# A change to a kernel

A Trainium2 kernel in raw Bass. Each change is traced through the code before it is run; then its result is given, and at the end why.

## The inputs

From the reference program:

~~~python
kernel_name = 'mk_seq_postln_d1_jaxref_r4_27f0d5'
~~~

The reference program's inputs, by name, type and shape:

~~~text
L0_attn_x: float32 [4, 2048, 256]
L0_attn_wq: float32 [256, 256]
L0_attn_wk: float32 [256, 256]
L0_attn_wv: float32 [256, 256]
L0_attn_wo: float32 [256, 256]
L0_ffn_r1_w: float32 [128, 262]
L0_ffn_r1_b: float32 [128]
L0_ffn_r2_w: float32 [32, 128]
L0_ffn_w_up: float32 [32, 1024, 256]
L0_ffn_w_down: float32 [32, 256, 512]
L0_ffn_a_up: float32 [16, 256, 256]
L0_ffn_a_down: float32 [16, 256, 128]
~~~

## The kernel

This version passes the check below. Parts that the changes do not touch are left out, as marked.

~~~python
from contextlib import ExitStack
import numpy as np
import concourse.bass as bass
from concourse import mybir
P = 128
HEADS = 4
HD = 64
D = 256
HID = 128
NSTAT = 6
E = 32
TOPK = 2
# ... lines 13 to 17 left out
SPARSE_EPS = 1e-6
# ... lines 19 to 28 left out
AX = mybir.AxisListType
# ... lines 30 to 33 left out
def wait(eng, semaphore, value, passed):
    eng.wait_ge(semaphore, value)
    if not isinstance(value, int):
# ... lines 37 to 45 stand in the diff
    (("qt", 1),),
    (("qt_read", 1), ("kt", 1)),
# ... lines 48 to 50 left out
    (("x1t_read", 2), ("wo", 1), ("hidden", 2)),
    (("hidden_read", 2), ("wo_read", 1), ("ln", 1), ("xt", -1)),
# ... lines 53 to 58 stand in the diff
    for b in range(NB):
        long = list(reversed(range(4, NT)))
        fill = [(b - 1, t) for t in (3, 2, 1, 0)] if b else []
        for n, t in enumerate(long):
# ... lines 63 to 68 left out
def attention_slots(NB, NT):
    order = tile_order(NB, NT)
    count = len(order)
    units = [(m, h) for m in range(count) for h in range(HEADS)]
    banks = [order[m][1] // 4 + 1 for m, _ in units]
    chunks = [(u, c) for u, n in enumerate(banks) for c in range(n)]
    start = [sum(banks[:HEADS * m]) for m in range(count + 1)]
    total = len(chunks)
    products, done = [[] for _ in range(total + 2)], 0
# ... lines 78 to 82 left out
    span = [(start[m], start[m + 1]) for m in range(count)] + [(total, total + 2)] * 2
    m = 0
    while m < count - 1:
        if order[m][1] < 4 <= order[m + 1][1]:
            half = (start[m] + start[m + 2]) // 2
            span[m], span[m + 1] = (start[m], half), (half, start[m + 2])
            m += 1
        m += 1
    projected = NT + 4
    early, late = ([[] for _ in range(total + 3)] for _ in range(2))
    at, made = 0, {}
    late[0].append(("xt", projected))
    for s in range(count + 2):
# ... lines 96 to 99 left out
        for r, steps in enumerate(ROUNDS):
# ... lines 101 to 103 left out
            at = min(max(at, lo + offset), total + 2)
            for k, back in steps:
                of = s - back
                if k.removesuffix("_read") in PROJECTION:
                    of += projected
                    if not projected <= of < NB * NT:
                        continue
                elif not 0 <= of < count:
# ... lines 112 to 125 stand in the diff
    FIRST = NT + 4
    assert FIRST % 2 == 0 and COUNT % 4 == 0
    def slot(b, t):
        return NT + t if t < 4 and b % 2 else t
    projected = [(n // NT, n % NT) if n < FIRST else
                 (order[n - FIRST][0] + (2 if order[n - FIRST][1] < 4 else 1), order[n - FIRST][1])
# ... lines 132 to 137 stand in the diff
    nth = [owner[:g].count(owner[g]) for g in range(CHUNKS)]
    copies = [owner.count(e) for e in range(2)]
    def keys(g):
        u, c = chunks[g]
        return c * CH, min((c + 1) * CH, (order[units[u][0]][1] + 1) * P)
    def key_cols(g):
        u, c = chunks[g]
        lo, hi = keys(g)
        at = slot(order[units[u][0]][0], 4 * c) * P
# ... lines 147 to 158 left out
    with ExitStack() as ctx:
        def sb(name, shape, dt=F32):
            return ctx.enter_context(nc.sbuf_tensor(name, shape, dt))
        def sem(name):
            return ctx.enter_context(nc.semaphore(name))
        s_ps = ctx.enter_context(nc.psum_tensor("scores_ps", [P, AHEAD, CH], F32))
        t_ps = ctx.enter_context(nc.psum_tensor("probs_t_ps", [P, 2, CH], F32))
        o_ps = ctx.enter_context(nc.psum_tensor("out_ps", [P, HEADS, HD], F32))
        m_ps = ctx.enter_context(nc.psum_tensor("misc_ps", [P, CH], F32))
# ... lines 168 to 182 left out
        products = sb("products", [P, 4, 8, HD // 2])
# ... lines 184 to 188 left out
        y = sb("y", [P, D])
        x1 = sb("x1", [P, 2, D + NSTAT])
# ... lines 191 to 198 stand in the diff
        rstd = sb("rstd", [P, 1])
        powers_of = sb("powers_of", [P, 2])
# ... lines 201 to 213 stand in the diff
        qk_proj, qk_copied, rope_mul, roped_ready = sem("qk_proj"), sem("qk_copied"), sem("rope_mul"), sem("roped_ready")
        roped_twice = sem("roped_twice")
# ... lines 216 to 226 left out
        abs_ready, moments_ready, stats_ready = sem("abs_ready"), sem("moments_ready"), sem("stats_ready")
# ... lines 228 to 234 stand in the diff
        def first_tiles(eng, body):
# ... lines 236 to 240 left out
        def _(sp):
            sp.dma_start(w_raw[:, 0:W_O], dram["w_qkv"]).then_inc(weights_loaded, 16)
            def load_xt(n, r, tile, used):
                if used is not None:
                    wait(sp, xt_split, used, sp_passed)
                sp.dma_start(x_t[:, r], dram["x_t"][tile]).then_inc(xt_loaded[r], 16)
            for t in range(2):
                load_xt(t, t, t, None)
            sp.dma_start(cos_sin[:], dram["cos_sin"]).then_inc(weights_loaded, 16)
# ... lines 250 to 255 stand in the diff
            def row(m):
                b, t = order[m]
                return (b * NT + t) * P
            def store(m):
                r = m % 2
# ... lines 261 to 272 stand in the diff
                    b, t = projected[n]
                    load_xt(n, n % 2, b * NT + t, n - 1)
                if m >= 2:
                    sp.wait_ge(resid_done, ONE + m - 1)
# ... lines 277 to 291 stand in the diff
                pe.sem_inc(semaphore, ONE)
            def three(out, parts_l, parts_r, start=True, stop=True):
                for n, (a, b) in enumerate(((0, 0), (0, 1), (1, 0))):
                    mm = pe.matmul(out, parts_l(a), parts_r(b), start=start and n == 0, stop=stop and n == 2)
                return mm
            def project(out, ring, cols):
                for c in range(2):
                    mm = three(out, lambda a: x_t_parts[:, ring, a, c, :], lambda b: w_qkv[:, b, c, cols],
                               start=c == 0, stop=c == 1)
                return mm
            def turn_heads(out, first):
                for h in range(HEADS):
                    mm = pe.transpose(out[:, h * P:(h + 1) * P],
# ... lines 305 to 329 left out
            def claim(who, semaphore, value, beside=None):
                if user[0] != beside or beside is None:
                    while reads:
                        pe.wait_ge(*reads.pop(0))
                reads.append((semaphore, value))
                user[0] = who
# ... lines 336 to 389 left out
            def step(kind, k):
# ... lines 391 to 410 left out
                elif kind == "wo":
                    claim("wo", resid_done, ONE + k + 1)
                    for c in range(2):
                        mm = three(m_ps[:, 0:D], lambda a: attn_t[:, a, c, :], lambda b: w_o[:, b, c, :],
                                   start=c == 0, stop=c == 1)
                    mm.then_inc(wo_done, 1)
                elif kind == "x1t":
# ... lines 418 to 421 left out
                    pe.transpose(m_ps[0:NSTAT, 2 * P:3 * P], x1[:, k % 2, D:D + NSTAT], ident[:]).then_inc(x1_turned, 1)
                elif kind == "hidden" and k % 2:
                    claim("hidden", hid_copied, ONE + k // 2 + 1, beside="wo")
                    out = m_ps[:, D:2 * D]
                    for c in range(2):
                        three(out, lambda a: w_r1[:, a, c, :], lambda b: x1_t[:, b, c].rearrange("p a b -> p (a b)"),
# ... lines 428 to 433 stand in the diff
            while reads:
                pe.wait_ge(*reads.pop(0))
        @block.scalar
        def _(act):
            for semaphore in (exp_done, hid_copied, qk_copied, v_copied, q_copied, probs_copied[1]):
                act.sem_inc(semaphore, ONE)
            def upper_xt(n, r, loaded, start=False):
                act.wait_ge(xt_loaded[r], loaded)
                if not start:
                    act.wait_ge(v_proj, n - 1)
                act.copy(x_t_parts[:, r, 0], x_t[:, r]).then_inc(xt_upper, 1)
# ... lines 445 to 497 left out
            def copy(g):
                lo, hi = keys(g)
                act.wait_ge(probs_turned, ONE + g + 1)
                act.wait_ge(values_done, ONE + max(g - PT_RING + 1, 0))
                act.copy(probs_t[:, g % PT_RING, 0:hi - lo], t_ps[:, g % 2, 0:hi - lo]).then_inc(probs_copied[1], 1)
# ... lines 503 to 516 left out
            def step(kind, k):
# ... lines 518 to 531 left out
                elif kind == "ot_read":
                    act.wait_ge(attn_turned, ONE + k + 1)
                    if FIRST + k < COUNT:
                        act.wait_ge(v_proj, FIRST + k + 1)
                    act.copy(attn_t[:, 0].rearrange("p a b -> p (a b)"), m_ps[:, 0:D]).then_inc(attn_upper, 1)
                elif kind == "stats":
# ... lines 538 to 544 stand in the diff
                    side = k % 2
# ... lines 546 to 556 stand in the diff
            expd = [1]
            walk(main, step)
        @block.vector
        def _(dve):
            for semaphore in (attn_ready, resid_done, k_lower, probs_copied[0], sums_read, rope_mul):
                dve.sem_inc(semaphore, ONE)
# ... lines 563 to 568 stand in the diff
                dve.tensor_copy(upper, src).then_inc(weights_split, 1)
                dve.drain()
                dve.tensor_tensor(lower, src, raw(upper), ALU.subtract).then_inc(weights_split, 1)
            src = w_raw[0:NSTAT, W_R1S:W_END]
            dve.tensor_copy(w_r1s[:, 0, :], src).then_inc(weights_split, 1)
            dve.drain()
            dve.tensor_tensor(w_r1s[:, 1, :], src, raw(w_r1s[:, 0, :]), ALU.subtract).then_inc(weights_split, 1)
            def lower_k(out_ps, n, cols):
                dve.wait_ge(k_upper, n + 1)
                low = k_st[HD:P, :, cols]
                dve.tensor_tensor(low, out_ps[HD:P, :].rearrange("p (h d) -> p h d", h=HEADS), raw(low),
                                  ALU.subtract).then_inc(k_lower, 1)
# ... lines 581 to 607 left out
            def copy(g):
                lo, hi = keys(g)
                dve.wait_ge(probs_turned, ONE + g + 1)
                dve.wait_ge(values_done, ONE + max(g - PT_RING + 1, 0))
                dve.tensor_copy(probs_t[:, g % PT_RING, 0:hi - lo], t_ps[:, g % 2, 0:hi - lo])\
                   .then_inc(probs_copied[0], 1)
# ... lines 614 to 618 left out
            def step(kind, k):
# ... lines 620 to 645 left out
                elif kind == "ln":
# ... lines 647 to 650 left out
                    dve.tensor_scalar(mean_var[:, 2:3], mean_var[:, 1:2], LN_EPS, None, ALU.add).then_inc(var_ready, 1)
# ... lines 652 to 659 left out
                elif kind == "stats":
                    row = x1[:, r, 0:D]
                    dve.bn_stats(moments[:, 6:12], row)
                    dve.tensor_reduce(x1[:, r, D + 2:D + 3], row, AX.X, ALU.min)
                    dve.tensor_reduce(x1[:, r, D + 3:D + 4], row, AX.X, ALU.max)
# ... lines 665 to 671 stand in the diff
                       .then_inc(moments_ready, 1)
                elif kind == "x1t_read":
                    dve.wait_ge(x1_upper, k + 1)
                    side = r
                    dve.tensor_tensor(x1_t[:, 1, :, side], m_ps[:, 0:D].rearrange("p (a b) -> p a b", b=P),
                                      raw(x1_t[:, 0, :, side]), ALU.subtract)
                    dve.tensor_tensor(x1_ts[:, 1, side], m_ps[0:NSTAT, D:D + P], raw(x1_ts[:, 0, side]),
# ... lines 679 to 684 stand in the diff
        @block.gpsimd
        def _(pool):
# ... lines 687 to 689 left out
            wait(pool, consts_set, 6, pool_passed)
            for m in (ident, ident_b):
                pool.affine_select(out=m[:], in_=m[:], compare_op=ALU.not_equal, fill=1.0, base=0,
# ... lines 693 to 698 stand in the diff
                    .then_inc(xt_split, 1)
# ... lines 700 to 702 left out
            def split_q(m):
                pool.wait_ge(q_upper, m + 1)
                pool.tensor_tensor(q_parts[:, m % 2, 1], q_t[:, :, cols(*order[m])], raw(q_parts[:, m % 2, 0]),
                                   ALU.subtract).then_inc(q_split, 1)
# ... lines 707 to 731 left out
def rope_products(eng, cos_sin, qk, products, t):
    even, odd = (qk[:, :, :, a] for a in range(2))
    for a, (x, table) in enumerate(((even, 0), (odd, 1), (even, 1), (odd, 0))):
        f = cos_sin[:, table, t, :] if isinstance(t, int) else \
            cos_sin[:, table, bass.ds(t, 1), :].rearrange("p a b -> p (a b)")
        last = eng.tensor_tensor(products[:, a], x, f.unsqueeze(1).to_broadcast([P, 8, HD // 2]), ALU.mult)
    return last
def rope_sums(eng, products, roped):
    eng.tensor_tensor(roped[:, :, 0, :, 0], products[:, 0], products[:, 1], ALU.subtract)
    return eng.tensor_tensor(roped[:, :, 0, :, 1], products[:, 2], products[:, 3], ALU.add)
def chunk_owner(banks, c, u):
# ... lines 743 to 749 stand in the diff
    SL = slot_token.shape[2]
    COLS = E * SL
# ... lines 752 to 755 left out
    with ExitStack() as ctx:
        def sb(name, shape, dt=F32):
            return ctx.enter_context(nc.sbuf_tensor(name, shape, dt))
        def sem(name):
# ... lines 760 to 776 stand in the diff
        lane_hot = sb("lane_hot", [P, 2, LOT, P])
        lane_off = sb("lane_off", [P, 2, P])
        lane_at = sb("lane_at", [P, 2, LOT])
# ... lines 780 to 786 stand in the diff
        iota_c = sb("iota_c", [P, COLS])
# ... lines 788 to 795 left out
        base_e = sb("base_e", [P, 1])
# ... lines 797 to 806 stand in the diff
        col_ready, listed = sem("col_ready"), sem("listed")
        LISTED, ODD = 2, LOT // 2 + 1
        def at(tensor, n, width=1):
            return tensor[:].rearrange("p a b c -> p (a b c)")[:, bass.ds(n, width)]
        pool_passed, sp_passed = sem("pool_passed_b"), sem("sp_passed_b")
# ... lines 812 to 823 stand in the diff
        def _(pool):
            pool.memset(ident[:], 0.0).then_inc(cleared, 1)
            pool.memset(same_e[:], 0.0).then_inc(cleared, 1)
            pool.memset(before_g[:], 0.0).then_inc(cleared, 1)
            wait(pool, cleared, 3, pool_passed)
            pool.affine_select(out=ident[:], in_=ident[:], compare_op=ALU.not_equal, fill=1.0, base=0,
                               pattern=[[-1, P]], channel_multiplier=1).then_inc(consts, 1)
            pool.iota(iota_p[:], [[1, P]], base=0, channel_multiplier=0,
                      allow_small_or_imprecise_dtypes=True).then_inc(consts, 1)
            pool.iota(iota_c[:], [[1, COLS]], base=0, channel_multiplier=0,
                      allow_small_or_imprecise_dtypes=True).then_inc(consts, 1)
            pool.iota(rank_e[:], [[-1, E]], base=E, channel_multiplier=0,
                      allow_small_or_imprecise_dtypes=True).then_inc(consts, 1)
            pool.iota(token1[:], [[P, TG], [N, G]], base=1, channel_multiplier=1,
                      allow_small_or_imprecise_dtypes=True).then_inc(consts, 1)
            pool.iota(base_i[:], [[0, 1]], base=0, channel_multiplier=1).then_inc(consts, 1)
            n = 3
            for m, ds_ in ((same_e, range(1 - G, G)), (before_g, range(1, G))):
                for d in ds_:
                    wait(pool, cleared, n, pool_passed)
                    pool.affine_select(out=m[:], in_=m[:], compare_op=ALU.not_equal, fill=1.0, base=-d * E,
# ... lines 845 to 850 stand in the diff
                wait(pool, lane_odd, ODD + (LOT // 2) * (b - 1), pool_passed)
                pool.tensor_copy(lane_at[:, r], at(dest_lo, LOT * b, LOT)).then_inc(lane_copied, 1)
                wait(pool, lane_copied, ONE + b + 1, pool_passed)
# ... lines 854 to 858 left out
                    lanes(2 * j + r, r)
# ... lines 860 to 875 stand in the diff
                for n in range(1, LOT, 2):
                    h = n // 2 % 2
                    act.activation(lane_off[:, h], iota_p[:], ACT.Abs, scale=-1.0, bias=lane_at[:, r, n:n + 1])
                    act.drain()
                    act.activation(lane_hot[:, r, n, :], lane_off[:, h], ACT.Relu, scale=-1.0, bias=unit[:])\
                       .then_inc(lane_odd, 1)
            with act.Fori(0, LOTS // 2) as j:
                for r in range(2):
# ... lines 884 to 900 stand in the diff
                if j % 4 == 3:
                    mm.then_inc(key_turned, 1)
            pe.wait_ge(cleared, CLEARED)
            with pe.Fori(0, BITS) as i:
                pe.wait_ge(counted, i + 1)
                pe.matmul(ps[0][:, 0:2], same_r[:], cnt_r[:], start=True, stop=True).then_inc(summed, 1)
            for n, (m, c) in enumerate(((same_e, 1), (before_g, 2), (before_g, 3))):
                pe.wait_ge(counted, BITS + 1 + n)
                pe.matmul(ps[1 + n][:, 0:1], m[:], cnt[:, c:c + 1], start=True, stop=True).then_inc(summed, 1)
            pe.wait_ge(slots_ready, 1)
            for j in range(TG):
                mm = pe.transpose(ps[4 + j // 4][:, (j % 4) * P:(j % 4 + 1) * P], count[:, j * P:(j + 1) * P], ident[:])
            mm.then_inc(slots_turned, 1)
            def lists(b, r, first=False, last=False):
                pe.wait_ge(col_ready, b + 1)
                for n in range(LOT):
# ... lines 917 to 920 left out
                    mm = pe.matmul(ps[0][:, 0:2 * COLS], lane_hot[:, r, n, :], col_hot[:, r, n].rearrange("p a b -> p (a b)"),
                                   start=first and n == 0, stop=last and n == LOT - 1, skip_group_check=True)
                mm.then_inc(listed, 1)
# ... lines 924 to 929 left out
            lists(LOTS - 2, 0)
# ... lines 931 to 986 stand in the diff
                dve.wait_ge(key_turned, c + 1)
# ... lines 988 to 994 stand in the diff
            dve.tensor_copy(same_r[:], same_e[:])
            dve.tensor_scalar(cand[:].bitcast(I32), thr[:].bitcast(I32), 1 << (BITS - 1), None, ALU.bitwise_or)
            dve.drain()
            for i in range(BITS):
# ... lines 999 to 1001 left out
                dve.tensor_scalar(passed, keys_[:], cand[:], None, ALU.is_ge, ALU.add,
                                  accum_out=cnt_r[:, 0:1]).then_inc(counted, 1)
# ... lines 1004 to 1035 left out
            dve.scalar_tensor_tensor(offset[:], base_e[:], float(SL * P), ps[3][:, 0:1], ALU.mult, ALU.add)
            dve.drain()
            dve.scalar_tensor_tensor(count[:], count[:], offset[:], above[:], ALU.add, ALU.mult).then_inc(slots_ready, 1)
            dve.wait_ge(slots_turned, 1)
# ... lines 1040 to 1045 stand in the diff
                dve.tensor_reduce(dest[:, :, :, k], work[:], AX.X, ALU.add)
                dve.drain()
            dve.tensor_scalar(dest_i[:], dest[:], -1.0, None, ALU.add)
# ... lines 1049 to 1088 left out
def experts(nc, dram, T, cap, slot_token, slot_weight, w_raw, w_loaded):
    SL = slot_token.shape[2]
    slots = [min(P, cap - t * P) for t in range(SL)]
    PAIRS = INTER // P + 1
    PART = W // PAIRS
    assert W % PAIRS == 0 and SL >= 2
    with ExitStack() as ctx:
        def sb(name, shape, dt=F32):
            return ctx.enter_context(nc.sbuf_tensor(name, shape, dt))
        def sem(name):
            return ctx.enter_context(nc.semaphore(name))
        up_ps = ctx.enter_context(nc.psum_tensor("up_ps", [P, 2, 2, 512], F32))
        y_ps = ctx.enter_context(nc.psum_tensor("y_ps", [P, 2, 512], F32))
        x_ps = ctx.enter_context(nc.psum_tensor("x_ps", [P, 2, 512], F32))
        w = sb("w", [P, 2, 2, W], F32R)
        rows = sb("rows", [P, 2, SL, D])
# ... lines 1105 to 1113 left out
        cleared, ident_set = sem("rows_cleared"), sem("ident3_set")
# ... lines 1115 to 1122 left out
        pool_passed, sp_passed = sem("pool_passed_c"), sem("sp_passed_c")
# ... lines 1124 to 1309 left out
def last_norm(nc, acc, out, NTT):
    A = 4
    RING = 5
# ... lines 1313 to 1315 left out
    with ExitStack() as ctx:
        def sb(name, shape, dt=F32):
            return ctx.enter_context(nc.sbuf_tensor(name, shape, dt))
        def sem(name):
            return ctx.enter_context(nc.semaphore(name))
# ... lines 1321 to 1330 left out
        loaded = [sem(f"ln_loaded{r}") for r in range(RING)]
        stored = [sem(f"ln_stored{r}") for r in range(RING)]
        pool_passed, sp_passed = sem("pool_passed_d"), sem("sp_passed_d")
# ... lines 1334 to 1366 left out
        def _(dve):
# ... lines 1368 to 1377 left out
            def shifts(n):
                r = n % RING
                dve.wait_ge(rstd_ready, n + 1)
                dve.scalar_tensor_tensor(shift[:, r].unsqueeze(2), mean_var[:, r, :, 0:1], -1.0, rstd[:, r].unsqueeze(2),
                                         ALU.mult, ALU.mult).then_inc(shift_ready, 1)
# ... lines 1383 to 1387 left out
def build(nc, dram, out, NB, NT):
    NTT = NB * NT
    T = NTT * P
    cap = 5 * T // (4 * E)
# ... lines 1392 to 1405 stand in the diff
    theta = np.array(THETA, np.uint32).view(np.float32)
    angle = (np.arange(NT * P, dtype=np.float32)[:, None] * theta).astype(np.float64)
    tables = np.stack([np.cos(angle), np.sin(angle)]) * HD ** -0.25
    tables = tables.astype(np.float32).reshape(2, NT, P, HD // 2).transpose(2, 0, 1, 3)
# ... lines 1410 to 1413 left out
def kernel(**inputs):
# ... lines 1415 to 1418 left out
    NB, S, _ = x.shape
    NT = S // P
# ... lines 1421 to 1437 left out
    dram = {k[3:]: nc.dram_tensor(k, v.shape, F32, kind="ExternalInput").ap() for k, v in arrays.items()}
# ... lines 1439 to 1442 left out
~~~

## The check

Each version is built for the chip and then run in the instruction-level simulator with its race detector on. The run must end, and the outputs must be finite and agree with the reference within bounds. A version can fail by a data race, a semaphore race, a deadlock, NaN or inf, wrong values, a read of memory that it has not written, or a refusal by the build. The simulator fills memory that was never written with NaN and refuses most reads of bytes that still belong to an earlier tile. The race detector takes semaphore waits and drains, with what follows from them, as order. Queue order serves between TensorE's matmuls and transposes, except in the row-tile case below; on another engine it does not order a compute instruction's write after an earlier compute instruction's read, whatever the distance. It also counts as data races, when nothing orders them, two engines on one PSUM bank and 32-partition quadrant, reads included; two matmuls from different row tiles of one tiling mode into one bank and quadrant; and two Pool instructions in which different Q7 cores both read or both write the same 16 partitions, the cores being counted from each operand's start partition. A wait on an engine's compute instruction covers its earlier compute instructions. Most reads of SBUF or PSUM bytes last written under another tensor's name are refused, padding included.

## Change 1, to the kernel above

~~~diff
--- before.py
+++ after.py
@@ -37,9 +37,10 @@
         eng.sem_inc(passed, 1)
 ONE = 1
 AHEAD = 4
-PROBS_RING = 8
+PROBS_RING = 6
 PT_RING = 4
 CH = 512
+GROUP = 8
 def raw(ap):
     return ap.bitcast(F32)
 ROUNDS = (
@@ -53,6 +54,7 @@
     (("x1", 1),),
     (("stats", 1), ("dup", 0)),
 )
+ROUTER = ("logits_read", "share", "first", "first_hit", "second", "second_hit", "gates")
 PROJECTION = ("qt", "kt", "proj", "v", "rope", "xt", "dup")
 def tile_order(NB, NT):
     order = []
@@ -112,14 +114,28 @@
                     continue
                 if k.endswith("_read") and made[k[:-5], of] < at:
                     early[at].append((k, of))
+                    made[k, of] = at
                 else:
                     made[k, of] = at
                     late[at].append((k, of))
     for m in range(2, count):
         late[start[m - 1] - 2].append(("q_split", m))
-    return order, units, chunks, banks, products, early, late
-def attention(nc, dram, NB, NT):
-    order, units, chunks, banks, products_at, early, late = attention_slots(NB, NT)
+    groups = token_groups(order)
+    for j, tiles in enumerate(groups):
+        at = made["hidden_read", tiles[-1]]
+        for n, kinds in enumerate((("gelu",), (), ("logits", "logits_read"), ("chances",), ("share",), ("first",),
+                                   ("first_hit",), ("second",), ("second_hit",), ("gates",))):
+            late[min(at + 1 + n, total + 2)].extend((k, j) for k in kinds)
+    return order, units, chunks, banks, products, early, late, groups
+def token_groups(order):
+    groups = []
+    for m, (b, t) in enumerate(order):
+        if m == 0 or len(groups[-1]) == GROUP or order[m - 1][1] == 4 and t == 3:
+            groups.append([])
+        groups[-1].append(m)
+    return groups
+def attention(nc, dram, NB, NT, routed, best_w, gate):
+    order, units, chunks, banks, products_at, early, late, groups = attention_slots(NB, NT)
     CHUNKS = len(chunks)
     first_chunk = np.concatenate([[0], np.cumsum(banks)]).tolist()
     COUNT = NB * NT
@@ -132,6 +148,18 @@
                  for n in range(COUNT)]
     nth_projected = {bt: n for n, bt in enumerate(projected)}
     assert len(nth_projected) == COUNT and max(b for b, _ in projected) == NB - 1
+    group_of = {m: j for j, tiles in enumerate(groups) for m in tiles}
+    places, runs = {}, []
+    for j, tiles in enumerate(groups):
+        runs.append([])
+        for n, m in enumerate(sorted(tiles, key=lambda x: order[x])):
+            places[m] = n
+            b, t = order[m]
+            last = runs[j][-1] if runs[j] else None
+            if last and last[0] == b and last[2] == t:
+                last[2], last[4] = t + 1, n + 1
+            else:
+                runs[j].append([b, t, t + 1, n, n + 1])
     def cols(b, t):
         return slice(slot(b, t) * P, (slot(b, t) + 1) * P)
     owner = [chunk_owner(banks[u], c, u) for u, c in chunks]
@@ -191,8 +219,6 @@
         x1_t = sb("x1_t", [P, 2, 2, 2, P], F32R)
         x1_ts = sb("x1_ts", [NSTAT, 2, 2, P], F32R)
         absolute = sb("absolute", [P, D])
-        junk = sb("junk", [P, D])
-        squares = sb("squares", [P, D])
         part = sb("part", [P, 1])
         moments = sb("moments", [P, 12])
         mean_var = sb("mean_var", [P, 4])
@@ -201,13 +227,18 @@
         power = sb("power", [P, 3])
         part_max = sb("part_max", [P, 8, 4])
         neg_max = sb("neg_max", [P, 8])
-        hidden = sb("hidden", [P, 2, 2, P])
+        hidden = sb("hidden", [P, GROUP, P])
+        w_r2 = sb("w_r2", [P, E])
+        b_r1 = sb("b_r1", [P, 1])
+        rank_e = sb("pick_rank", [P, E])
+        chance, work, hit, left = (sb(f"pick_{n}", [P, GROUP, E]) for n in ("chance", "work", "hit", "left"))
+        top = sb("top", [P, 4, GROUP])
         ident = sb("ident", [P, P])
         ident_b = sb("ident_b", [P, P], BF16)
         causal = sb("causal", [P, P], BF16)
         w_raw = probs[:].rearrange("p a b -> p (a b)")
         weights_loaded, consts_set, masks_set = sem("weights_loaded"), sem("consts_set"), sem("masks_set")
-        weights_split = sem("weights_split")
+        weights_split, router_loaded = sem("weights_split"), sem("router_loaded")
         xt_loaded = [sem(f"xt_loaded{r}") for r in range(2)]
         xrow_loaded = [sem(f"xrow_loaded{r}") for r in range(2)]
         xt_upper, xt_split, v_proj, v_copied = sem("xt_upper"), sem("xt_split"), sem("v_proj"), sem("v_copied")
@@ -228,7 +259,8 @@
         x1_turned, x1_upper, x1_split = sem("x1_turned"), sem("x1_upper"), sem("x1_split")
         hid_done, hid_copied = sem("hid_done"), sem("hid_copied")
         x1_stored = [sem(f"x1_stored{r}") for r in range(2)]
-        hid_stored = [sem(f"hid_stored{r}") for r in range(2)]
+        gelu_done, shifted, chances_ready, logits_done = (
+            sem("gelu_done"), sem("shifted"), sem("chances_ready"), sem("logits_done"))
         pool_passed, sp_passed = sem("pool_passed_a"), sem("sp_passed_a")
         block = ctx.enter_context(nc.Block())
         W_O, W_R1, W_R1S, W_END = np.cumsum([2 * 3 * D, 2 * D, 2 * HID, HID]).tolist()
@@ -250,6 +282,8 @@
             sp.dma_start(w_raw[:, W_O:W_R1], dram["w_o"]).then_inc(weights_loaded, 16)
             sp.dma_start(w_raw[:, W_R1:W_R1S], dram["w_r1"]).then_inc(weights_loaded, 16)
             sp.dma_start(w_raw[0:NSTAT, W_R1S:W_END], dram["w_r1s"]).then_inc(weights_loaded, 16)
+            sp.dma_start(w_r2[:], dram["w_r2"]).then_inc(router_loaded, 16)
+            sp.dma_start(b_r1[:], dram["b_r1"]).then_inc(router_loaded, 16)
             with sp.Fori(1, FIRST // 2) as j:
                 for r in range(2):
                     load_xt(2 * j + r, r, 2 * j + r, 2 * j + r - 1)
@@ -261,12 +295,6 @@
                 sp.wait_ge(x1_ready, m + 1)
                 for to in ("x1", "acc"):
                     sp.dma_start(dram[to][row(m):row(m) + P, :], x1[:, r, 0:D]).then_inc(x1_stored[r], 16)
-            def store_hidden(j):
-                sp.wait_ge(hid_copied, ONE + j + 1)
-                for a in range(2):
-                    m = 2 * j + a
-                    sp.dma_start(dram["hidden"][:, row(m):row(m) + P], hidden[:, j % 2, a, :])\
-                      .then_inc(hid_stored[j % 2], 16)
             for m in range(COUNT):
                 n = FIRST + m
                 if n < COUNT:
@@ -277,15 +305,10 @@
                 sp.dma_start(x_row[:, m % 2, :], dram["x"][row(m):row(m) + P, :]).then_inc(xrow_loaded[m % 2], 16)
                 if m >= 2:
                     store(m - 2)
-                if m >= 4 and m % 2 == 0:
-                    store_hidden(m // 2 - 2)
             for m in (COUNT - 2, COUNT - 1):
                 store(m)
-            for j in (COUNT // 2 - 2, COUNT // 2 - 1):
-                store_hidden(j)
             for r in range(2):
                 sp.wait_ge(x1_stored[r], 16 * COUNT)
-                sp.wait_ge(hid_stored[r], 8 * COUNT)
         @block.tensor
         def _(pe):
             for semaphore in (values_done, scores_ready, probs_turned, attn_turned, x1_turned, kt_turned):
@@ -428,6 +451,15 @@
                               start=c == 0, stop=False)
                     three(out, lambda a: w_r1s[:, a, :], lambda b: x1_ts[:, b].rearrange("p a b -> p (a b)"),
                           start=False).then_inc(hid_done, 1)
+                elif kind == "logits":
+                    claim("logits", shifted, k + 1)
+                    if k == 0:
+                        pe.wait_ge(router_loaded, 32)
+                    pe.wait_ge(gelu_done, k + 1)
+                    for n, m in enumerate(groups[k]):
+                        mm = pe.matmul(m_ps[:, places[m] * E:(places[m] + 1) * E], hidden[:, n, :], w_r2[:],
+                                       start=True, stop=True)
+                    mm.then_inc(logits_done, 1)
             for g in range(AHEAD):
                 scores(g)
             walk(main, step)
@@ -538,7 +570,8 @@
                     act.wait_ge(x1_ready, k + 1)
                     act.wait_ge(stats_ready, ONE + k)
                     row = x1[:, k % 2, 0:D]
-                    act.activation(squares[:], row, ACT.Square, accum_out=powers_of[:, 1:2])
+                    act.activation(absolute[:], row, ACT.Square, accum_out=powers_of[:, 1:2])
+                    act.drain()
                     act.activation(absolute[:], row, ACT.Abs).then_inc(abs_ready, 1)
                 elif kind == "x1t_read":
                     act.wait_ge(x1_turned, ONE + k + 1)
@@ -546,11 +579,23 @@
                     act.copy(x1_t[:, 0, :, side], m_ps[:, 0:D].rearrange("p (a b) -> p a b", b=P))
                     act.copy(x1_ts[:, 0, side], m_ps[0:NSTAT, D:D + P]).then_inc(x1_upper, 1)
                 elif kind == "hidden_read" and k % 2:
-                    j = k // 2
-                    act.wait_ge(hid_done, j + 1)
-                    if j >= 2:
-                        act.wait_ge(hid_stored[j % 2], 32 * (j // 2))
-                    act.copy(hidden[:, j % 2].rearrange("p a b -> p (a b)"), m_ps[:, D:2 * D]).then_inc(hid_copied, 1)
+                    act.wait_ge(hid_done, k // 2 + 1)
+                    j = group_of[k]
+                    n = groups[j].index(k - 1)
+                    if n == 0 and j:
+                        act.wait_ge(logits_done, j)
+                    act.copy(hidden[:, n:n + 2].rearrange("p a b -> p (a b)"), m_ps[:, D:2 * D])\
+                       .then_inc(hid_copied, 1)
+                elif kind == "gelu":
+                    if k == 0:
+                        act.wait_ge(router_loaded, 32)
+                    act.drain()
+                    part = hidden[:, 0:len(groups[k])].rearrange("p a b -> p (a b)")
+                    act.activation(part, part, ACT.Gelu, bias=b_r1[:]).then_inc(gelu_done, 1)
+                elif kind == "chances":
+                    act.wait_ge(shifted, k + 1)
+                    part = chance[:, 0:len(groups[k])].rearrange("p a b -> p (a b)")
+                    act.activation(part, part, ACT.Exp).then_inc(chances_ready, 1)
             for m in range(2):
                 split_q(m)
             exp(0)
@@ -563,6 +608,7 @@
             dve.memset(power[:, 0:1], -0.5).then_inc(consts_set, 1)
             dve.memset(power[:, 1:3], 0.5).then_inc(consts_set, 1)
             dve.memset(part[:], 1.0 / D).then_inc(consts_set, 1)
+            dve.wait_ge(masks_set, 4)
             dve.wait_ge(weights_loaded, 80)
             for parts, src in ((w_qkv, w_raw[:, 0:W_O]), (w_o, w_raw[:, W_O:W_R1]), (w_r1, w_raw[:, W_R1:W_R1S])):
                 upper, lower = (parts[:, a].rearrange("p a b -> p (a b)") for a in range(2))
@@ -665,7 +711,7 @@
                     dve.drain()
                     dve.bn_aggr(x1[:, r, D:D + 2], moments[:, 6:12])
                     dve.wait_ge(abs_ready, k + 1)
-                    dve.scalar_tensor_tensor(junk[:], absolute[:], SPARSE_EPS, part[:].to_broadcast([P, D]),
+                    dve.scalar_tensor_tensor(work[:].rearrange("p a b -> p (a b)"), absolute[:], SPARSE_EPS, part[:].to_broadcast([P, D]),
                                              ALU.is_lt, ALU.mult, accum_out=x1[:, r, D + 5:D + 6])
                     dve.drain()
                     dve.tensor_scalar(powers_of[:, 0:1], x1[:, r, D + 1:D + 2], D / (D - 1.0), None, ALU.mult)\
@@ -679,6 +725,71 @@
                                       ALU.subtract).then_inc(x1_split, 1)
                 elif kind == "kt_read":
                     lower_k(m_ps[:], k, cols(*projected[k]))
+                elif kind in ROUTER:
+                    pick(kind, k)
+            def pick(kind, j):
+                n = len(groups[j])
+                def wide(x):
+                    return x.unsqueeze(2).to_broadcast([P, n, E])
+                chance_, work_, hit_, left_ = (x[:, 0:n] for x in (chance, work, hit, left))
+                m1, best1, best2, total = (top[:, a, 0:n] for a in range(4))
+                ranks = rank_e[:].unsqueeze(1).to_broadcast([P, n, E])
+                if kind == "logits_read":
+                    dve.wait_ge(logits_done, j + 1)
+                    logits = m_ps[:, 0:n * E].rearrange("p (a e) -> p a e", e=E)
+                    dve.tensor_reduce(m1, logits, AX.X, ALU.max)
+                    dve.drain()
+                    dve.tensor_tensor(chance_, logits, wide(m1), ALU.subtract).then_inc(shifted, 1)
+                elif kind == "share":
+                    dve.wait_ge(chances_ready, j + 1)
+                    dve.tensor_reduce(total, chance_, AX.X, ALU.add)
+                    dve.drain()
+                    dve.reciprocal(total, total)
+                    dve.drain()
+                    dve.tensor_tensor(chance_, chance_, wide(total), ALU.mult)
+                    dve.drain()
+                elif kind in ("first", "second"):
+                    best = best1 if kind == "first" else best2
+                    among = chance_ if kind == "first" else left_
+                    dve.tensor_reduce(best, among, AX.X, ALU.max)
+                    dve.drain()
+                    dve.tensor_tensor(work_, among, wide(best), ALU.is_equal)
+                    dve.drain()
+                    dve.tensor_tensor(work_, work_, ranks, ALU.mult)
+                    dve.drain()
+                    dve.tensor_reduce(m1, work_, AX.X, ALU.max)
+                    dve.drain()
+                elif kind == "first_hit":
+                    put(j, best_w, m1, 0)
+                    dve.tensor_tensor(hit_, work_, wide(m1), ALU.is_equal)
+                    dve.drain()
+                    dve.scalar_tensor_tensor(left_, hit_, -2.0, chance_, ALU.mult, ALU.add)
+                    dve.drain()
+                elif kind == "second_hit":
+                    put(j, best_w, m1, 1)
+                    dve.tensor_tensor(work_, work_, wide(m1), ALU.is_equal)
+                    dve.drain()
+                    dve.tensor_tensor(work_, hit_, work_, ALU.add)
+                    dve.drain()
+                    dve.tensor_tensor(chance_, chance_, work_, ALU.mult)
+                    dve.drain()
+                    for b, t0, t1, n0, n1 in runs[j]:
+                        dve.scalar_tensor_tensor(routed[:, t0:t1, b, :], work_[:, n0:n1], 1.0, chance_[:, n0:n1],
+                                                 ALU.subtract, ALU.add)
+                elif kind == "gates":
+                    dve.tensor_tensor(total, best1, best2, ALU.add)
+                    dve.drain()
+                    dve.reciprocal(total, total)
+                    dve.drain()
+                    dve.tensor_tensor(best1, best1, total, ALU.mult)
+                    dve.tensor_tensor(best2, best2, total, ALU.mult)
+                    dve.drain()
+                    put(j, gate, best1, 0)
+                    put(j, gate, best2, 1)
+                    dve.drain()
+            def put(j, to, x, a):
+                for b, t0, t1, n0, n1 in runs[j]:
+                    dve.tensor_copy(to[:, t0:t1, b, a], x[:, n0:n1])
             for g in range(AHEAD):
                 maximum(g)
             walk(main, step)
@@ -693,6 +804,8 @@
                                    pattern=[[-1, P]], channel_multiplier=1).then_inc(masks_set, 1)
             pool.affine_select(out=causal[:], in_=causal[:], compare_op=ALU.is_ge, fill=MASKED, base=0,
                                pattern=[[-1, P]], channel_multiplier=1).then_inc(masks_set, 1)
+            pool.iota(rank_e[:], [[-1, E]], base=E, channel_multiplier=0,
+                      allow_small_or_imprecise_dtypes=True).then_inc(masks_set, 1)
             def lower_xt(n, r):
                 wait(pool, xt_upper, n + 1, pool_passed)
                 pool.tensor_tensor(x_t_parts[:, r, 1], x_t[:, r], raw(x_t_parts[:, r, 0]), ALU.subtract)\
@@ -743,7 +856,7 @@
     if banks == 1:
         return u % 2
     return 0 if c == 0 else 1
-def route(nc, dram, NTT, cap, slot_token, slot_weight, w_raw, w_loaded):
+def route(nc, dram, NTT, cap, routed, best_w, gate, slot_token, slot_weight, w_raw, w_loaded):
     G = P // E
     TG = NTT // G
     N = TG * P
@@ -760,17 +873,13 @@
             return ctx.enter_context(nc.semaphore(name))
         ps = [ctx.enter_context(nc.psum_tensor(f"route_ps{b}", [P, 512], F32)) for b in range(8)]
         full = [P, TG, G, E]
-        prob, work, hit1, hit2, routed = (sb(n, full) for n in ("prob", "work", "hit1", "hit2", "routed"))
+        prob, work, hit1, hit2 = (sb(n, full) for n in ("prob", "work", "hit1", "hit2"))
         key_t, above, equal, count = (sb(n, [P, N]) for n in ("key_t", "above", "equal", "count"))
         one = [P, TG, G]
-        best1, best2, best_w, total = (sb(n, one) for n in ("best1", "best2", "best_w", "total"))
-        gate = sb("gate", [P, TG, G, TOPK])
         dest, dest_hi, dest_lo = (sb(n, [P, TG, G, TOPK]) for n in ("dest", "dest_hi", "dest_lo"))
         dest_i, hi_i, lo_i = (sb(n, [P, TG, G, TOPK], I32) for n in ("dest_i", "hi_i", "lo_i"))
         token1 = sb("token1", one)
         rank_e = sb("rank_e", [P, E])
-        w_r2 = sb("w_r2", [P, E])
-        b_r1 = sb("b_r1", [P, 1])
         ident = sb("ident2", [P, P])
         same_e = sb("same_e", [P, P])
         before_g = sb("before_g", [P, P])
@@ -780,7 +889,6 @@
         col_eq = sb("col_eq", [P, 2, LOT, COLS])
         col_hot = sb("col_hot", [P, 2, LOT, 2, COLS])
         unit = sb("unit", [P, 1])
-        hpre = sb("hpre", [P, NTT * P])
         key_b = sb("key_b", [P, N], BF16)
         passed_b = sb("passed_b", [P, N], BF16)
         iota_p = sb("iota_p", [P, P])
@@ -797,10 +905,9 @@
         base_i = sb("base_i", [P, 1], I32)
         empty = sb("empty", [P, COLS])
         tok_f = sb("tok_f", [P, COLS])
-        loaded, consts, cleared = sem("route_loaded"), sem("route_consts"), sem("route_cleared")
-        gelu_done, logits_done, shifted, exped = sem("gelu_done"), sem("logits_done"), sem("shifted"), sem("exped")
-        hid_loaded = [sem(f"hid_loaded{b}") for b in range(NTT // 16)]
-        key_ready, key_turned, key_copied = sem("key_ready"), sem("key_turned"), sem("key_copied")
+        consts, cleared, rank_off, hits_ready = (
+            sem("route_consts"), sem("route_cleared"), sem("rank_off"), sem("hits_ready"))
+        key_turned = sem("key_turned")
         counted, summed = sem("counted"), sem("summed")
         slots_ready, slots_turned = sem("slots_ready"), sem("slots_turned")
         dest_ready, lane_copied, lane_even, lane_odd = sem("dest_ready"), sem("lane_copied"), sem("lane_even"), sem("lane_odd")
@@ -812,12 +919,6 @@
         block = ctx.enter_context(nc.Block())
         @block.sync
         def _(sp):
-            sp.dma_start(w_r2[:], dram["w_r2"]).then_inc(loaded, 16)
-            sp.dma_start(b_r1[:], dram["b_r1"]).then_inc(loaded, 16)
-            for b in range(NTT // 16):
-                for g in range(G):
-                    part = slice((g * TG + 4 * b) * P, (g * TG + 4 * b + 4) * P)
-                    sp.dma_start(hpre[:, part], dram["hidden"][:, part]).then_inc(hid_loaded[b], 16)
             for e in range(2):
                 load_weights(sp, dram, w_raw, w_loaded, e, 0, e)
         @block.gpsimd
@@ -845,6 +946,13 @@
                                        pattern=[[1, P]], channel_multiplier=-1).then_inc(cleared, 1)
                     n += 1
             pool.sem_inc(lane_copied, ONE)
+            pool.memset(unit[:], 1.0).then_inc(consts, 1)
+            wait(pool, consts, 7, pool_passed)
+            ranks = rank_e[:].unsqueeze(1).to_broadcast([P, NTT, E])
+            for k, hit in enumerate((hit1, hit2)):
+                own = best_w[:].rearrange("p a b k -> p (a b) k")[:, :, k:k + 1].to_broadcast([P, NTT, E])
+                pool.tensor_tensor(hit[:].rearrange("p a b c -> p (a b) c"), ranks, own, ALU.subtract)\
+                    .then_inc(rank_off, 1)
             wait(pool, dest_ready, 1, pool_passed)
             def lanes(b, r):
                 wait(pool, listed, LISTED + b - 1, pool_passed)
@@ -860,16 +968,14 @@
         CLEARED = 3 + (2 * G - 1) + (G - 1)
         @block.scalar
         def _(act):
-            act.wait_ge(loaded, 32)
-            for b in range(NTT // 16):
-                act.wait_ge(hid_loaded[b], 16 * G)
-                for g in range(G):
-                    part = hpre[:, (g * TG + 4 * b) * P:(g * TG + 4 * b + 4) * P]
-                    act.activation(part, part, ACT.Gelu, bias=b_r1[:]).then_inc(gelu_done, 1)
+            act.wait_ge(consts, 7)
+            for k, hit in enumerate((hit1, hit2)):
+                act.wait_ge(rank_off, k + 1)
+                flat = hit[:].rearrange("p a b c -> p (a b c)")
+                act.activation(flat, flat, ACT.Abs)
+                act.drain()
+                act.activation(flat, flat, ACT.Relu, scale=-1.0, bias=unit[:]).then_inc(hits_ready, 1)
             act.sem_inc(lane_odd, ODD)
-            act.wait_ge(shifted, NTT // 16)
-            flat = prob[:].rearrange("p a b c -> p (a b c)")
-            act.activation(flat, flat, ACT.Exp).then_inc(exped, 1)
             def lanes(b, r):
                 act.wait_ge(lane_copied, ONE + b + 1)
                 act.wait_ge(listed, LISTED + b - 1)
@@ -884,17 +990,7 @@
                     lanes(2 * j + r, r)
         @block.tensor
         def _(pe):
-            pe.wait_ge(loaded, 32)
-            for b in range(NTT // 16):
-                pe.wait_ge(gelu_done, G * (b + 1))
-                for a in range(16):
-                    q = 16 * b + a
-                    tile = (q % G) * TG + q // G
-                    mm = pe.matmul(ps[b][:, a * E:(a + 1) * E], hpre[:, tile * P:(tile + 1) * P], w_r2[:],
-                                   start=True, stop=True)
-                mm.then_inc(logits_done, 1)
             pe.wait_ge(consts, 1)
-            pe.wait_ge(key_ready, 1)
             for j in range(TG):
                 mm = pe.transpose(ps[4 + j // 4][:, (j % 4) * P:(j % 4 + 1) * P],
                                   routed[:, j].rearrange("p g e -> p (g e)"), ident[:])
@@ -931,56 +1027,9 @@
             lists(LOTS - 1, 1, last=True)
         @block.vector
         def _(dve):
-            def bc(x):
-                return x[:].rearrange("p a b -> p (a b)").unsqueeze(2).to_broadcast([P, NTT, E])
             def rows(x):
                 return x[:].rearrange("p a b c -> p (a b) c")
-            m1 = best1[:].rearrange("p a b -> p (a b)")
-            for b in range(NTT // 16):
-                dve.wait_ge(logits_done, b + 1)
-                logits = ps[b][:].rearrange("p (a e) -> p a e", e=E)
-                dve.tensor_reduce(m1[:, 16 * b:16 * (b + 1)], logits, AX.X, ALU.max)
-                dve.drain()
-                dve.tensor_tensor(rows(prob)[:, 16 * b:16 * (b + 1), :], logits,
-                                  m1[:, 16 * b:16 * (b + 1)].unsqueeze(2).to_broadcast([P, 16, E]),
-                                  ALU.subtract).then_inc(shifted, 1)
-            dve.wait_ge(exped, 1)
-            tot = total[:].rearrange("p a b -> p (a b)")
-            dve.tensor_reduce(tot, rows(prob), AX.X, ALU.add)
-            dve.drain()
-            dve.reciprocal(tot, tot)
-            dve.drain()
-            dve.tensor_tensor(rows(prob), rows(prob), bc(total), ALU.mult)
-            dve.drain()
             dve.wait_ge(consts, 6)
-            ranks = rank_e[:].unsqueeze(1).to_broadcast([P, NTT, E])
-            def first_best(x, best, hit):
-                dve.tensor_reduce(best[:].rearrange("p a b -> p (a b)"), rows(x), AX.X, ALU.max)
-                dve.drain()
-                dve.tensor_tensor(rows(work), rows(x), bc(best), ALU.is_equal)
-                dve.drain()
-                dve.tensor_tensor(rows(work), rows(work), ranks, ALU.mult)
-                dve.drain()
-                dve.tensor_reduce(best_w[:].rearrange("p a b -> p (a b)"), rows(work), AX.X, ALU.max)
-                dve.drain()
-                dve.tensor_tensor(rows(hit), rows(work), bc(best_w), ALU.is_equal)
-                dve.drain()
-            first_best(prob, best1, hit1)
-            dve.scalar_tensor_tensor(rows(routed), rows(hit1), -2.0, rows(prob), ALU.mult, ALU.add)
-            dve.drain()
-            first_best(routed, best2, hit2)
-            dve.tensor_tensor(rows(work), rows(hit1), rows(hit2), ALU.add)
-            dve.drain()
-            dve.tensor_tensor(rows(prob), rows(prob), rows(work), ALU.mult)
-            dve.drain()
-            dve.scalar_tensor_tensor(rows(routed), rows(work), 1.0, rows(prob), ALU.subtract, ALU.add)\
-               .then_inc(key_ready, 1)
-            dve.tensor_tensor(total[:], best1[:], best2[:], ALU.add)
-            dve.drain()
-            dve.reciprocal(total[:], total[:])
-            dve.drain()
-            dve.tensor_tensor(gate[:, :, :, 0], best1[:], total[:], ALU.mult)
-            dve.tensor_tensor(gate[:, :, :, 1], best2[:], total[:], ALU.mult)
             dve.tensor_copy(base_e[:], base_i[:])
             dve.memset(thr[:], 0.0)
             for c in range(TG // 4):
@@ -988,7 +1037,6 @@
                 dve.tensor_copy(key_t[:, c * 512:(c + 1) * 512], ps[4 + c][:])
             dve.drain()
             dve.tensor_copy(key_b[:], key_t[:].bitcast(BF16).rearrange("p (n a) -> p n a", a=2)[:, :, 1])
-            dve.memset(unit[:], 1.0)
             dve.memset(raw(cnt_r[:, 1:2]), 0.0)
             dve.wait_ge(cleared, CLEARED)
             dve.drain()
@@ -1040,6 +1088,7 @@
             for c in range(TG // 4):
                 dve.tensor_copy(rows(prob)[:, 16 * c:16 * (c + 1), :], ps[4 + c][:].rearrange("p (a e) -> p a e", e=E))
             dve.drain()
+            dve.wait_ge(hits_ready, 2)
             for k, hit in enumerate((hit1, hit2)):
                 dve.tensor_tensor(rows(work), rows(hit), rows(prob), ALU.mult)
                 dve.drain()
@@ -1392,14 +1441,15 @@
     SL = -(-cap // P)
     for name in ("x1", "acc"):
         dram[name] = nc.dram_tensor(f"{name}_rows", (T, D), F32).ap()
-    dram["hidden"] = nc.dram_tensor("hidden_cols", (HID, T), F32).ap()
     with ExitStack() as ctx:
         slot_token = ctx.enter_context(nc.sbuf_tensor("slot_token", [P, E, SL], I32))
         slot_weight = ctx.enter_context(nc.sbuf_tensor("slot_weight", [P, E, SL], F32))
         w_loaded = [ctx.enter_context(nc.semaphore(f"w_loaded{r}")) for r in range(2)]
-        attention(nc, dram, NB, NT)
+        routed = ctx.enter_context(nc.sbuf_tensor("routed", [P, NT, NB, E], F32))
+        best_w, gate = (ctx.enter_context(nc.sbuf_tensor(n, [P, NT, NB, TOPK], F32)) for n in ("best_w", "gate"))
+        attention(nc, dram, NB, NT, routed, best_w, gate)
         w_raw = ctx.enter_context(nc.sbuf_tensor("w_raw", [P, 2, W], F32))
-        route(nc, dram, NTT, cap, slot_token, slot_weight, w_raw, w_loaded)
+        route(nc, dram, NTT, cap, routed, best_w, gate, slot_token, slot_weight, w_raw, w_loaded)
         experts(nc, dram, T, cap, slot_token, slot_weight, w_raw, w_loaded)
     last_norm(nc, dram["acc"], out, NTT)
 def rope_tables(NT):
~~~

### Trace

1. Hunks in order.
- PROBS_RING goes from 8 to 6; GROUP=8 and ROUTER are new.
- `attention_slots` records `made` for early reads and appends ten router stages per group to `late`. `token_groups`, `places` and `runs` are new.
- `junk` and `squares` go; `hidden` becomes [P,8,128]; `w_r2`, `b_r1`, `rank_e`, `chance`, `work`, `hit`, `left` and `top` arrive, with new semaphores.
- SP loads the router weights and no longer stores hidden.
- PE gains `logits` in m_ps.
- ACT squares into `absolute`, copies hidden per group, and runs Gelu and Exp.
- DVE waits `masks_set` 4, uses `work` as the stats scratch, and gains `pick`.
- Pool gains an iota.
- `route` loses its logits, softmax and top-2 code; Pool and ACT rebuild hit1 and hit2.
- `build` allocates `routed`, `best_w` and `gate`.

2. Does w_raw still fit in probs? W_END = 1536+512+256+128 = 2432 columns; the ring has 6*512 = 3072. It fits. The ring's waits lie in omitted lines.

3. Start-up: could `dve.wait_ge(masks_set, 4)` hang? Pool waits `consts_set` 6, and the DVE memsets stand before the new wait. Pool's two ident selects, the causal select and the iota make 4. The wait is met, and it orders `rank_e` before DVE's later reads.

4. ACT's `absolute`: Square writes, `act.drain()`, Abs writes. The previous tile's DVE read is covered by `act.wait_ge(stats_ready, ONE + k)`.

5. `hidden`: group 0 copies pairs at n=0,2,4,6; `act.drain()` precedes the in-place Gelu. PE waits `gelu_done` k+1. The next group's first copy waits `logits_done` j, which PE's last matmul raises, so PE's reads finish first. Groups are cut at 8 or after tile 4 followed by 3. Pairs rely on even group starts; the full `tile_order` is omitted, but COUNT%4==0 and batches with four fills are consistent with that.

6. `b_r1` and `w_r2`: ACT and PE each wait `router_loaded` 32, the total of two DMAs of 16. Only the full count is used.

7. m_ps at `logits`: `claim("logits", shifted, k + 1)` drains all outstanding readers, and the next claimant waits for DVE's subtract. Eight tiles times 32 columns is 256 fp32, in one bank. Each matmul has start=True and writes different columns; the Trainium skill states that `first_mm` clears bits, not data, so earlier columns survive.

8. Could that claim deadlock? `logits` and `logits_read` both sit in late[at+3], after the ordinary steps. If a product read by DVE in a later slot stands just before, PE waits for a DVE step that follows `logits_read`, which itself waits for PE. Whether such a product falls at at+3 depends on `offset` (lines 101 to 103, omitted) and on the omitted rounds. It remains possible, not shown.

9. `pick`, drains. `first`: reduce, drain, compare, drain, multiply, drain, reduce, drain. `first_hit` and `second_hit` drain between dependent operations. The last read in `second_hit` (the writes to `routed`) has no drain, but stats drains before its `work` write and `gates` drains too. The chance_ handoff runs `shifted`, Exp, `chances_ready`, `share`. No race there.

10. `work` across stages. `first` leaves rank products in `work_`, and `first_hit` one slot later reads them: `dve.tensor_tensor(hit_, work_, wide(m1), ALU.is_equal)`. Likewise `second` leaves them for `second_hit`. The stats step now writes the whole of `work` ([P,8*32] = 256 = D columns) with zeros and 1/256. The stages are at at+6 and at+7, and at+8 and at+9. Ordinary steps were appended first, so a stats in late[at+7] runs after `first` and before `first_hit`; one in late[at+9] does the same to `second_hit`. Does any line hold stats away? None is printed: the router stages are placed only by `min(at + 1 + n, total + 2)`.

11. Where stats falls. hidden_read is round 6 of nine, stats round 8, and `at` never goes backwards. Spans are four heads times banks: short tile 4, two-bank tile 8, and a short tile followed by a two-bank one is evened to 6 each. If offsets spread proportionally, rounded down (the deciding line is omitted), a span of 6 puts hidden_read at lo+3 and stats at lo+5, so stats falls at at+2 and then at+8, after `first_hit` and before `second`: harmless. Spans of 4 give at+1, at+5 and at+9, harmful. A span of 8 gives at+2 and at+10, harmless. Another spacing could miss both windows, but several groups with different spans each offer two.

12. Consequence. `m1` holds a rank of 1 to 32 while `work_` holds 0 or 1/256, so `hit_` is all zero, `left_` equals `chance_`, and `second` picks the first expert again. `best_w[...,1]` and `routed` are then wrong but finite; routing changes. All is in order on one queue with drains, so no race is reported.

13. `route`, removed waits. `key_ready` is gone: PE reads `routed`, written by DVE in the preceding block; the block boundary must order it, and `routed` keeps its name. `prob` is now first written from ps[4+c] before its use. For hit1 and hit2, Pool subtracts and raises `rank_off`, ACT does Abs, drain, Relu with `unit`, and DVE waits `hits_ready` 2. `consts` gains a seventh increment, the Pool memset of `unit`, and ACT waits 7. The 1-|rank difference| form gives 1 on a match and 0 otherwise. DVE's `wait_ge(consts, 6)` still covers `base_i`: all seven increments come from Pool's compute instructions, and base_i's iota stands earlier in Pool's queue than the memset of `unit`. The layout [P,NT,NB,E] matches [P,TG,G,E] for NB=4.

14. Space: `attention` loses 4 KiB of probs and 2 KiB of scratch, and gains 2 KiB of hidden, about 4 KiB of pick buffers and the shared tensors. The total cannot be formed.

15. Weighing. Synchronisation of the new work is mostly closed. The open danger that printed lines support is `work`, live between two slots while stats overwrites it; with plausible spacing it is met on every schedule. A deadlock at the logits claim is less supported. The forecast is wrong routing, hence wrong values, with real doubt because the spacing lines are unseen.

Verdict before the run: it gives wrong values (chance of passing: 45 in 100).

### Result

The version deadlocked.

~~~text
DeadlockException: Deadlock detected!
simulate(): machine quiescent with 6 timeline(s) still parked — deadlock:
  Core 0: PE waits for DVE, DVE waits for PE.
  The program has branches, so an instruction said to be still to come may never run.
  Core 0: PE is stuck at I-2838 (EventSemaphore, just before kernel.py:460): k_lower (Sem124) is 30 and must be >= 31. DVE I-17300 (TensorTensor, kernel.py:625) would add 1, but comes 3 instructions after I-17296, where DVE is stuck; 34 more instructions would add to it.
  Core 0: DVE is stuck at I-17296 (TensorReduce, kernel.py:740): logits_done (Sem157) is 0 and must be >= 1. PE I-2846 (Matmult, kernel.py:460) would add 1, but comes 8 instructions after I-2838, where PE is stuck; 8 more instructions would add to it.
  Core 0: PL is stuck at I-21918 (EventSemaphore, just before kernel.py:850): qk_copied (Sem116) is 31 and must be >= 32. ACT I-12770 (TensorCopy, kernel.py:480) would add 1, but comes 4 instructions after I-12764, where ACT is stuck; 33 more instructions would add to it.
  Core 0: ACT is stuck at I-12764 (EventSemaphore, just before kernel.py:534): probs_turned (Sem130) is 130 and must be >= 131. PE I-2854 (Matmult, kernel.py:388) would add 1, but comes 14 instructions after I-2838, where PE is stuck; 510 more instructions would add to it.
  Core 0: SP is stuck at I-160 (DMACopy, kernel.py:305): resid_done (Sem140) is 10 and must be >= 11. DVE I-17346 (TensorTensor, kernel.py:690) would add 1, but comes 39 instructions after I-17296, where DVE is stuck; 54 more instructions would add to it.
~~~

## Trying a fix

Step 8's cycle: PE's `logits` claim awaits `k_lower` 31, raised by `kt_read`, which DVE reaches after `logits_read`, stuck on `logits_done`. Logits must sit at a tile's end, past all `m_ps` reads. Step 10's `work` overwrite needs each selection and its hit in one slot.

~~~diff
--- before.py
+++ after.py
@@ -94,4 +94,5 @@
     early, late = ([[] for _ in range(total + 3)] for _ in range(2))
     at, made = 0, {}
+    groups = token_groups(order)
     late[0].append(("xt", projected))
     for s in range(count + 2):
@@ -119,11 +120,14 @@
                     made[k, of] = at
                     late[at].append((k, of))
+        for j, tiles in enumerate(groups):
+            if s == tiles[-1] + 2:
+                made["logits", j] = at
+                late[at].extend((kind, j) for kind in ("gelu", "logits", "logits_read"))
     for m in range(2, count):
         late[start[m - 1] - 2].append(("q_split", m))
-    groups = token_groups(order)
     for j, tiles in enumerate(groups):
-        at = made["hidden_read", tiles[-1]]
-        for n, kinds in enumerate((("gelu",), (), ("logits", "logits_read"), ("chances",), ("share",), ("first",),
-                                   ("first_hit",), ("second",), ("second_hit",), ("gates",))):
+        at = made["logits", j]
+        for n, kinds in enumerate((("chances",), ("share",), ("first", "first_hit"), ("second", "second_hit"),
+                                   ("gates",))):
             late[min(at + 1 + n, total + 2)].extend((k, j) for k in kinds)
     return order, units, chunks, banks, products, early, late, groups
~~~

After the last round of a tile no printed step leaves `m_ps` unread, so the claim looks only backwards; the next tile's products are appended later. The next group's hidden copy comes two tiles on. `work` is dead between slots, and a drain precedes the stats write. No space is added. The risks are a product in an omitted round whose reader falls in the next tile, and faults in the rewritten routing that the deadlock hid. Chance of passing: 68 in 100.

The patched version passed the check.

The run confirms that the cycle is gone; the patched version was not run on a chip. The patch cures it and gives up the slots between Gelu and `logits`, so PE waits for Gelu in the same slot. "must sit at a tile's end" is too strong: any slot without an unread product would do, if it comes after the group's last hidden copy and before the next group's first. "needs each selection and its hit in one slot" also is: a separate scratch would serve, and no run tested that hunk alone.

## Why change 1 failed

A new user of `m_ps` has to come, in every engine's order, after the reads of the products that its claim waits for. The printed scheduler and `claim` give this rule. Before the change every product and read was placed in round order inside one loop; the router stages were appended after it, by slot number alone. A chip would hang too: the Trainium skill's page on debugging hangs names unsatisfiable semaphore waits as a cause.

The trace in hindsight. Step 8 found the mechanism, "PE waits for a DVE step that follows `logits_read`", then left it as "possible, not shown", and step 15 ranked it below the `work` overwrite. It assumed the exact spacing was needed. The printed placement was enough to rank it higher: in the printed rounds the reads of `qt`, `wo` and `hidden` stand in the round after the product, so a slot that ends between a product and its read leaves the read to `early` of a later slot, and `min(at + 1 + n, total + 2)` takes no account of rounds. The product that the run met was `kt`, whose read stands in the left-out rounds; the messages show that DVE came to it after `logits_read`. Step 7 is true of the data, but it left to step 8 the question where those readers stand in DVE's order.

Steps 10 to 12, on `work`, describe a hazard that the failing run never reached: `logits_done` was still 0. The patched version keeps the shared `work` but puts each selection and its hit in one slot, which closes that window; no run shows whether the overwrite would have happened. Step 12's certainty rested on step 11's guessed spacing, and step 15's "met on every schedule" went beyond step 11, which allowed that another spacing could miss both windows. The forecast of wrong values was false: the run never came to an output.

To carry over. When a change adds a user of a shared PSUM tile to a slot schedule, list for that slot every earlier product that the new user's claim waits for and that is still unread, and check that its reader comes, on its own engine's queue, before any wait for the new user's result or for what follows from it.
